# A change to a kernel

A Trainium2 kernel in raw Bass. Each change is traced through the code before it is run; then its result is given, and at the end why.

## The inputs

From the reference program:

~~~python
kernel_name = 'mk_gnn_preln_d1_gnn_r8_615f7c'
~~~

The reference program's inputs, by name, type and shape:

~~~text
x: float32 [1250, 768]
src: int32 [20000]
dst: int32 [20000]
edge_type_34: int32 [20000]
L0_gnn_W_rel: float32 [34, 768, 768]
L0_gnn_W_root: float32 [768, 768]
L0_gnn_b_rgcn: float32 [768]
L0_gnn_W_gcn: float32 [768, 768]
L0_gnn_b_gcn: float32 [768]
~~~

## The kernel

This version passes the check below. Parts that the changes do not touch are left out, as marked.

~~~python
import concourse.bass as bass
from concourse import mybir
from contextlib import ExitStack
def relational_gnn_kernel(
    nc: bass.Bass,
    x: bass.AP,
    src: bass.AP,
    dst: bass.AP,
    edge_type: bass.AP,
    W_rel: bass.AP,
    W_root: bass.AP,
    b_rgcn: bass.AP,
    W_gcn: bass.AP,
    b_gcn: bass.AP,
    out: bass.AP,
):
    f32, f32r, f16, i32 = mybir.dt.float32, mybir.dt.float32r, mybir.dt.float16, mybir.dt.int32
    ALU = mybir.AluOpType
    ACT = mybir.ActivationFunctionType
    AX = mybir.AxisListType
    P = 128
    N, D = x.shape
    E = src.shape[0]
    R = W_rel.shape[0]
    ND, NB = 125, 10
    EP, ET = 125, 160
    assert ND * NB == N and EP * ET == E
    RECIPROCAL = (1 << 20) // ND + 1
    assert N * RECIPROCAL < 1 << 24 and all(n * RECIPROCAL >> 20 == n // ND for n in range(N))
    KC = D // P
    HALF = D // 2
    BANK = 512
    G = R + NB
    MSG_TILES = (E + R * P) // P
    U = 6
    AGG_TILES = -(-((E + NB * (P - 1)) // P) // U) * U
    TW = 192
    assert MSG_TILES % 2 == 0 and max(MSG_TILES, AGG_TILES) < TW
    assert MSG_TILES * P + ET < 1 << 15
    LAYERS = R + 2
    WN = KC * D
    EPS = 1e-5
    EARLY = 2
    COLS = ET // (NB - EARLY)
    assert COLS * (NB - EARLY) == ET
    SURE_PAIRS = ET // 2
    assert 2 * SURE_PAIRS <= MSG_TILES and ET % 2 == 0 and (MSG_TILES - 2 * SURE_PAIRS) % NB == 0
    AGG_GROUPS = AGG_TILES // U
    SURE_GROUPS = -(-E // (U * P))
    LAYER, BLK, TOTAL, END = range(4)
    h_dram = nc.dram_tensor("h_rows", (N, D), f32, kind="Internal").ap()
    msg_dram = nc.dram_tensor("message_rows", (MSG_TILES * P, D), f32, kind="Internal").ap()
    inv_dram = nc.dram_tensor("inverse_counts", (N * R, 1), f32, kind="Internal").ap()
    xw_dram = nc.dram_tensor("xw_rows", (N, D), f32, kind="Internal").ap()
    def nodes(ap):
        return ap.rearrange("(b d) f -> d b f", b=NB)
    def weights(ap):
        return ap.rearrange("(c p) n -> p c n", c=KC)
    with ExitStack() as ctx:
        def sb(name, shape, dt):
            return ctx.enter_context(nc.sbuf_tensor(name, shape, dt))
        def sem(name):
            return ctx.enter_context(nc.semaphore(name))
        ring_at = -(-nc.sbuf_base // 32) * 32
        sb("ring_memory", [P, 5 * WN], f32)
        free_at = [ring_at + 8 * WN]
        def placed(name, shape, dt, size):
            here = free_at[0]
            free_at[0] += -(-size // 32) * 32
            assert free_at[0] <= ring_at + 16 * WN
            return nc.alloc_sbuf_tensor_at(name, shape, dt, offset=here)
        wr = nc.alloc_sbuf_tensor_at("w_ring", [P, 2, 2, KC, D], f32r, offset=ring_at)
        wraw = nc.alloc_sbuf_tensor_at("w_raw", [P, KC, D], f32, offset=ring_at + 16 * WN)
        rows6 = wraw
        xt = sb("x_nodes", [ND, NB, D], f32)
        acc = sb("acc", [ND, NB, D], f32)
        rows = [sb(f"h_gathered{u}", [P, D], f32) for u in range(2)]
        ahi = [sb(f"a_hi{u}", [P, KC, P], f32r) for u in range(2)]
        alo = [sb(f"a_lo{u}", [P, KC, P], f32r) for u in range(2)]
        ysb = [sb(f"y_out{u}", [P, D], f32) for u in range(2)]
        idx_src = sb("idx_src", [P, TW], i32)
        idx_cell = sb("idx_cell", [P, TW], i32)
        idx_msg = sb("idx_msg", [P, TW], i32)
        idx_xw = sb("idx_xw", [P, TW], i32)
        dloc = sb("dst_local", [P, TW], f32)
        ctrl = sb("ctrl", [1, 4, TW], i32)
        dinv = sb("dinv", [ND, NB], f32)
        degree = sb("degree_kept", [ND, NB], f32)
        ident = sb("identity", [P, P], f32)
        iota_i = sb("iota_i", [P, R * NB], i32)
        iota_f = sb("iota_f", [P, TW], f32)
        iota_h = sb("iota_h", [P, R * NB], f16)
        part_i = sb("part_i", [P, 1], i32)
        part_f = sb("part_f", [P, 1], f32)
        idxbuf = [sb(f"idxbuf{u}", [P, 1], i32) for u in range(U)]
        cellbuf = [sb(f"cellbuf{u}", [P, 1], i32) for u in range(2)]
        invbuf = [sb(f"invbuf{u}", [P, 1], f32) for u in range(2)]
        selector = [sb(f"selector{u}", [P, P], f32) for u in range(3)]
        psT = [ctx.enter_context(nc.psum_tensor(f"psT{u}", [P, 2 * BANK], f32)) for u in range(2)]
        psY = [ctx.enter_context(nc.psum_tensor(f"psY{u}", [P, 2 * BANK], f32)) for u in range(2)]
        def tview(u, m):
            return psT[u][:, 0:D].rearrange("p (c m) -> p c m", c=KC)[:, :, 0:m]
        def product_view(bank, m):
            return bank[0:m, :].rearrange("p (h n) -> p h n", h=2)[:, :, 0:HALF]
        def yview(u, m):
            return product_view(psY[u], m)
        def agg_psum(n):
            bank = (psY[0], psY[1], psT[0])[n]
            return bank[0:ND, :].rearrange("p (h n) -> p h n", h=2)[:, :, 0:HALF]
        def halves(ap):
            return ap.rearrange("p (h n) -> p h n", h=2)
        s_edges, s_x, s_bias = sem("edges_loaded"), sem("x_loaded"), sem("bias_loaded")
        s_iota = sem("iota_made")
        s_dve = sem("vector_step")
        s_zero, s_fill = sem("zero_rows_made"), sem("zero_rows_stored")
        s_stats, s_std, s_norm = sem("stats_ready"), sem("std_ready"), sem("norm_ready")
        s_h, s_hst = sem("h_ready"), sem("h_stored")
        s_pos, s_sums, s_ctrl = sem("places_ready"), sem("small_products_copied"), sem("control_table_ready")
        s_dp1, s_dist, s_hotd = sem("dst_numbers_ready"), sem("distances_ready"), sem("dst_in_block_onehots_ready")
        s_wload, s_whi, s_wlo = sem("w_loaded"), sem("w_hi_ready"), sem("w_lo_ready")
        s_dT, s_dhi, s_dlo = sem("dense_transposed"), sem("dense_hi"), sem("dense_lo")
        s_dprod, s_dev = sem("dense_product"), sem("dense_evacuated")
        s_sm_in, s_sm = sem("small_operand"), sem("small_product")
        s_hot, s_tab = sem("onehots_ready"), sem("onehots_used")
        s_hot2, s_tab2 = sem("dst_onehots_ready"), sem("dst_onehots_used")
        s_tables2 = sem("dst_tables_ready")
        s_inv, s_invst = sem("inverse_ready"), sem("inverse_stored")
        s_deg, s_sdeg = sem("degree_ready"), sem("sqrt_degree_ready")
        s_tables = sem("tables_ready")
        s_rowi, s_celli = sem("row_index_copied"), sem("cell_index_copied")
        s_xb, s_rb = sem("x_plus_bias"), sem("root_plus_bias")
        s_rows = [sem(f"rows_gathered{u}") for u in range(2)]
        s_invg = [sem(f"inverse_gathered{u}") for u in range(2)]
        s_T, s_hi, s_lo = sem("tile_transposed"), sem("tile_hi"), sem("tile_lo")
        s_prod, s_evac = sem("tile_product"), sem("tile_evacuated")
        s_yst = [sem(f"messages_stored{u}") for u in range(2)]
        s_g6 = [[sem(f"agg{ph}_gathered{u}") for u in range(U)] for ph in range(2)]
        s_ai = [sem(f"agg{ph}_index") for ph in range(2)]
        s_sel = [sem(f"agg{ph}_selector") for ph in range(2)]
        s_ap = [sem(f"agg{ph}_product") for ph in range(2)]
        s_aa = [sem(f"agg{ph}_added") for ph in range(2)]
        s_passed = sem("waits_passed")
        s_xw, s_xwst = sem("xw_ready"), sem("xw_stored")
        s_fin, s_out = sem("out_ready"), sem("out_stored")
        s_self = sem("start_sums_ready")
        prep = ctx.enter_context(ExitStack())
        def tmp(name, shape, dt):
            return prep.enter_context(nc.sbuf_tensor(name, shape, dt))
        edges_i = placed("edges_i", [EP, 3, ET], i32, 12 * ET)
        src_f, dst_f, rel_f, blk_f, dp1_f, cell_f = (
            placed(name, [EP, ET], f32, 4 * ET) for name in ("src_f", "dst_f", "rel_f", "blk_f", "dp1_f", "cell_f"))
        scan_at = free_at[0]
        scan = placed("group_scan", [EP, G * ET], mybir.dt.int16, 2 * G * ET)
        hot = placed("group_onehot", [EP, G, ET], mybir.dt.int16, 2 * G * ET)
        pos_at = free_at[0]
        pos_f = placed("pos_f", [EP, 2, ET], f32, 8 * ET)
        pos_i = placed("pos_i", [EP, 2, ET], i32, 8 * ET)
        DEEP = COLS // 2
        distance = rows[1][0:EP, :].bitcast(f16)[:, 0:DEEP * P].rearrange("p (k n) -> p k n", k=DEEP)
        lo_i = pos_f[:, :, :].bitcast(i32)
        lo_f = tmp("lo_f", [EP, 2, ET], f32)
        hi_f = tmp("hi_f", [EP, 2, ET], f32)
        edge_v = tmp("edge_values", [EP, 3, ET], f32)
        tot = tmp("totals", [EP, G], f32)
        tots = tmp("totals_scan", [EP, G], f32)
        delta = tmp("delta", [EP, G], f32)
        savec = tmp("first_column", [EP, G], f32)
        tri = tmp("tri", [P, P], f32)
        ones = tmp("ones", [P, P], f32)
        c128 = tmp("c128", [P, P], f32)
        mcol = tmp("mask_columns", [P, 8], f32)
        masks = tmp("masks", [G, 3, P], f32)
        ncol = tmp("group_sizes", [G, 4], f32)
        ncol_i = tmp("group_sizes_i", [G, 2], i32)
        sums = tmp("small_products", [1, 2, TW + 2 + NB], f32)
        upto = tmp("blocks_up_to", [G, NB], f32)
        tri_t = tmp("tri_tiles", [G, G], f32)
        cmpt = tmp("starts_compared", [G, 2, TW], f32)
        rel_t = tmp("rel_of_tile", [P, TW], f32)
        stats = tmp("bn_stats", [ND, 2, 6], f32)
        mv = tmp("mean_var", [ND, NB, 2], f32)
        nrm = tmp("norm", [ND, 3, NB], f32)
        brow, bgcn = ysb[0][0:ND, :], ysb[1][0:ND, :]
        free_at[0] = scan_at
        oh_d = placed("dst_onehots", [EP, 2, DEEP, P], f16, 4 * DEEP * P)
        oh_lo1 = [placed(f"oh_lo1{u}", [EP, P], f32, 4 * P) for u in range(DEEP)]
        oh_m1 = [placed(f"oh_m1{u}", [EP, MSG_TILES], f32, 4 * MSG_TILES) for u in range(DEEP)]
        oh_c = [placed(f"oh_c{u}", [EP, NB * R], f16, 2 * NB * R) for u in range(DEEP)]
        assert free_at[0] <= pos_at
        oh_lo2 = [tmp(f"oh_lo2{u}", [EP, P], f16) for u in range(2)]
        oh_m2 = [tmp(f"oh_m2{u}", [EP, 3, AGG_TILES], f16) for u in range(2)]
        word = tmp("table_words", [P, 5, TW], i32)
        cnt = tmp("cell_counts", [ND, NB, R], f32)
        inv = tmp("inverse", [ND, NB, R], f32)
        deg = tmp("degree", [ND, 3, NB], f32)
        block = ctx.enter_context(nc.Block())
        def first_pair(j):
            return isinstance(j, int) and j == 0
        def every_pair(eng, pair, between=None):
            pair(0)
            with eng.Fori(1, SURE_PAIRS) as j:
                pair(j)
            if between:
                between()
            total = tiles_done(eng)
            with eng.Fori(SURE_PAIRS, MSG_TILES // 2) as j:
                with eng.If(2 * j < total):
                    pair(j)
        def layer_of(eng, t):
            word = eng.value_load(ctrl[0:1, LAYER, bass.ds(t, 1)], min_val=0, max_val=4 * R - 1)
            return word // 4, (word // 2) % 2, word % 2
        def tiles_done(eng):
            return eng.value_load(ctrl[0:1, TOTAL, 0:1], min_val=2 * SURE_PAIRS, max_val=MSG_TILES)
        def later_groups(eng, group):
            with eng.Fori(1, SURE_GROUPS) as j:
                group(j)
            total = dst_tiles_done(eng)
            with eng.Fori(SURE_GROUPS, AGG_GROUPS) as j:
                with eng.If(U * j < total):
                    group(j)
        def dst_tiles_done(eng):
            return eng.value_load(ctrl[0:1, TOTAL, 1:2], min_val=U * SURE_GROUPS, max_val=AGG_TILES)
        def tiles_to_end(eng, b):
            if b == NB - 1:
                return dst_tiles_done(eng)
            return eng.value_load(ctrl[0:1, END, b:b + 1], min_val=1, max_val=AGG_TILES)
        @block.sync
        def _(sp):
            for n, a in enumerate((src, dst, edge_type)):
                sp.dma_start(edges_i[:, n, :], a.rearrange("(p t) -> p t", p=EP)).then_inc(s_edges, 16)
            sp.dma_start(xt[:, :, :], nodes(x)).then_inc(s_x, 16)
            sp.dma_start(wraw[:, :, :], weights(W_root)).then_inc(s_wload, 16)
            sp.dma_start(brow, b_rgcn.partition_broadcast(ND)).then_inc(s_bias, 16)
            sp.dma_start(bgcn, b_gcn.partition_broadcast(ND)).then_inc(s_bias, 16)
            def load_relation(r):
                sp.wait_ge(s_wlo, 2 * r + 2)
                sp.wait_ge(s_whi, 2 * r + 2)
                sp.dma_start(wraw[:, :, :],
                             W_rel[bass.ds(r, 1), :, :].rearrange("o (c p) n -> p (o c) n", c=KC)
                             ).then_inc(s_wload, 16)
            sp.wait_ge(s_hst, 16 * EARLY)
            load_relation(0)
            sp.wait_ge(s_zero, 1)
            part = (MSG_TILES - 2 * SURE_PAIRS) // NB * P
            spare = part * D // (P * P)
            for b in range(NB):
                sp.wait_ge(s_hst, 16 * (b + 1))
                at = 2 * SURE_PAIRS * P + b * part
                sp.dma_start(msg_dram[at:at + part, :].rearrange("r (k d) -> (r k) d", d=P)
                             .rearrange("(n p) d -> p n d", p=P),
                             selector[0][:, :].unsqueeze(1).broadcast_to((P, spare, P))).then_inc(s_fill, 16)
            with sp.Fori(1, R) as r:
                load_relation(r)
            sp.wait_ge(s_wlo, 2 * R + 2)
            sp.wait_ge(s_whi, 2 * R + 2)
            sp.dma_start(wraw[:, :, :], weights(W_gcn)).then_inc(s_wload, 16)
            for b in range(NB):
                sp.wait_ge(s_xw, b + 1)
                sp.dma_start(xw_dram[b * ND:(b + 1) * ND, :], acc[:, b, :]).then_inc(s_xwst, 16)
            for b in range(NB):
                sp.wait_ge(s_fin, b + 1)
                sp.dma_start(out[b * ND:(b + 1) * ND, :], acc[:, b, :]).then_inc(s_out, 16)
            sp.wait_ge(s_out, 16 * NB)
        @block.gpsimd
        def _(pool):
            nc.gpsimd.iota(iota_i[:, :], [[1, R * NB]], base=0, channel_multiplier=0).then_inc(s_iota, 1)
            nc.gpsimd.iota(part_i[:, :], [[0, 1]], base=0, channel_multiplier=1).then_inc(s_iota, 1)
            nc.gpsimd.memset(selector[0][:, :], 0.0).then_inc(s_zero, 1)
            for n in range(2):
                cs = slice(n * KC // 2, (n + 1) * KC // 2)
                pool.wait_ge(s_whi, n + 1)
                nc.gpsimd.tensor_tensor(wr[:, 0, 1, cs, :], wraw[:, cs, :], wr[:, 0, 0, cs, :].bitcast(f32),
                                        ALU.subtract).then_inc(s_wlo, 1)
            pool.wait_ge(s_bias, 32)
            for b in range(NB):
                pool.wait_ge(s_h, b + 1)
                nc.gpsimd.tensor_tensor(xt[:, b, :], xt[:, b, :], bgcn, ALU.add).then_inc(s_xb, 1)
                pool.wait_ge(s_dev, b + 1)
                nc.gpsimd.tensor_tensor(acc[:, b, :], acc[:, b, :], brow, ALU.add).then_inc(s_rb, 1)
            pool.wait_ge(s_tables, 1)
            pool.wait_ge(s_hst, 16 * NB)
            def gather_h(t, u):
                nc.gpsimd.tensor_copy(idxbuf[u][:, :], idx_src[:, bass.ds(t, 1)]).then_inc(s_rowi, 1)
                pool.wait_ge(s_rowi, t + 1)
                pool.sem_inc(s_passed)
                nc.gpsimd.indirect_dma_start(
                    rows[u][:, :], None, h_dram,
                    bass.IndirectOffsetOnAxis(idxbuf[u][:, 0:1], 0)).then_inc(s_rows[u], 16)
            def gather_inverse(t, u):
                nc.gpsimd.tensor_copy(cellbuf[u][:, :], idx_cell[:, bass.ds(t, 1)]).then_inc(s_celli, 1)
                pool.wait_ge(s_celli, t + 1)
                pool.sem_inc(s_passed)
                nc.gpsimd.indirect_dma_start(
                    invbuf[u][:, :], None, inv_dram,
                    bass.IndirectOffsetOnAxis(cellbuf[u][:, 0:1], 0)).then_inc(s_invg[u], 16)
            def pair(j):
                for u in range(2):
                    pool.wait_ge(s_T, 2 * j + (u + 1))
                    gather_h(2 * j + (u + 2), u)
                    if not first_pair(j):
                        pool.wait_ge(s_evac, 2 * j + (u - 1))
                        pool.sem_inc(s_passed)
                    gather_inverse(2 * j + u, u)
            for u in range(2):
                gather_h(u, u)
            pool.wait_ge(s_invst, 16)
            pool.wait_ge(s_fill, 16 * NB)
            every_pair(pool, pair)
            for ph, index, table in ((0, idx_msg, msg_dram), (1, idx_xw, xw_dram)):
                def copy_index(w, u):
                    nc.gpsimd.tensor_copy(idxbuf[u][:, :], index[:, bass.ds(w, 1)]).then_inc(s_ai[ph], 1)
                def gather_rows(w, u):
                    pool.wait_ge(s_ai[ph], w + 1)
                    pool.sem_inc(s_passed)
                    nc.gpsimd.indirect_dma_start(
                        rows6[:, u, :], None, table,
                        bass.IndirectOffsetOnAxis(idxbuf[u][:, 0:1], 0)).then_inc(s_g6[ph][u], 16)
                if ph == 0:
                    pool.wait_ge(s_tables2, 1)
                    for u in range(2):
                        pool.wait_ge(s_rows[u], tiles_done(pool) * 8 + 16)
                        pool.sem_inc(s_passed)
                else:
                    pool.wait_ge(s_ai[0], dst_tiles_done(pool) + 2)
                    pool.sem_inc(s_passed)
                copy_index(0, 0)
                copy_index(1, 1)
                if ph == 0:
                    for u in range(2):
                        pool.wait_ge(s_yst[u], tiles_done(pool) * 8)
                        pool.sem_inc(s_passed)
                    pool.wait_ge(s_whi, 2 * LAYERS)
                    pool.wait_ge(s_wlo, 2 * LAYERS)
                else:
                    pool.wait_ge(s_xwst, 16 * NB)
                for u in range(U):
                    gather_rows(u, u)
                    if u + 2 < U:
                        copy_index(u + 2, u + 2)
                def copy_ahead(j, u):
                    ahead = (u + 2) % U
                    pool.wait_ge(s_g6[ph][ahead], 16 * (j + (u + 2) // U))
                    pool.sem_inc(s_passed)
                    copy_index(U * j + (u + 2), ahead)
                copy_ahead(0, U - 2)
                copy_ahead(0, U - 1)
                def group(j):
                    for u in range(U):
                        pool.wait_ge(s_ap[ph], U * j + (u - U + 1))
                        gather_rows(U * j + u, u)
                        copy_ahead(j, u)
                later_groups(pool, group)
        @block.scalar
        def _(act):
            def split_hi(dest):
                for n in range(2):
                    cs = slice(n * KC // 2, (n + 1) * KC // 2)
                    nc.scalar.copy(dest(cs), wraw[:, cs, :]).then_inc(s_whi, 1)
            def distances(g):
                if not (isinstance(g, int) and g == 0):
                    act.wait_ge(s_hotd, g)
                for k in range(DEEP):
                    last = nc.scalar.activation(distance[:, k, :], iota_h[0:EP, 1:P + 1], ACT.Abs,
                                                bias=dp1_f[:, bass.ds(g * DEEP + k, 1)], scale=-1.0)
                last.then_inc(s_dist, 1)
            def in_block_onehots(g, half):
                act.wait_ge(s_dist, g + 1)
                nc.scalar.activation(oh_d[:, half, :, :], distance[:, :, :], ACT.Relu,
                                     bias=ones[0:EP, 0:1], scale=-1.0).then_inc(s_hotd, 1)
            act.wait_ge(s_dp1, 1)
            distances(0)
            act.wait_ge(s_wload, 16)
            split_hi(lambda cs: wr[:, 0, 0, cs, :])
            act.wait_ge(s_stats, 1)
            nc.scalar.activation(nrm[:, 0, :], nrm[:, 1, :], ACT.Sqrt).then_inc(s_std, 1)
            act.wait_ge(s_norm, 1)
            act.wait_ge(s_x, 16)
            def dense_hi(b, u):
                act.wait_ge(s_dT, b + 1)
                nc.scalar.copy(ahi[u][:, :, 0:ND], tview(0, ND)).then_inc(s_dhi, 1)
            def block_h(b):
                if not first_pair(b):
                    act.wait_ge(s_dT, b)
                    act.wait_ge(s_hst, 16 * b)
                nc.scalar.activation(rows[0][0:ND, :].unsqueeze(1), xt[:, bass.ds(b, 1), :], ACT.Relu,
                                     bias=nrm[:, 2, bass.ds(b, 1)],
                                     scale=nrm[:, 1, bass.ds(b, 1)]).then_inc(s_h, 1)
                act.wait_ge(s_h, b + 1)
                act.dma_start(h_dram[bass.ds(b * ND, ND), :], rows[0][0:ND, :]).then_inc(s_hst, 16)
            def root_out(b, bank):
                act.wait_ge(s_dprod, b + 1)
                nc.scalar.activation(acc[:, bass.ds(b, 1), :].rearrange("p o (h n) -> p (o h) n", h=2),
                                     product_view(bank, ND), ACT.Copy).then_inc(s_dev, 1)
            for b in range(EARLY):
                block_h(b)
                dense_hi(b, b)
            for b in range(EARLY):
                root_out(b, psT[1])
            def second_half(b):
                k = b - EARLY
                dense_hi(b, 0)
                if not (isinstance(k, int) and k == 0):
                    act.wait_ge(s_tab, k * COLS)
                distances(2 * k + 1)
                in_block_onehots(2 * k + 1, 1)
            def first_half(b):
                k = b - EARLY
                block_h(b)
                act.wait_ge(s_tab, k * COLS - DEEP)
                distances(2 * k)
                in_block_onehots(2 * k, 0)
                root_out(b - 1, psY[0])
            block_h(EARLY)
            act.wait_ge(s_pos, 1)
            in_block_onehots(0, 0)
            second_half(EARLY)
            with act.Fori(EARLY + 1, NB) as b:
                first_half(b)
                second_half(b)
            root_out(NB - 1, psY[0])
            act.wait_ge(s_wload, 32)
            act.wait_ge(s_tab, ET)
            split_hi(lambda cs: wr[:, 1, 0, cs, :])
            act.wait_ge(s_ctrl, 1)
            def tile_hi(t, u):
                act.wait_ge(s_T, t + 1)
                nc.scalar.copy(ahi[u][:, :, :], tview(0, P)).then_inc(s_hi, 1)
            def split_next_hi(t, very_first):
                rel, slot, first = layer_of(act, t)
                with act.If(first == 1):
                    if not very_first:
                        act.wait_ge(s_prod, t)
                    act.wait_ge(s_wload, rel * 16 + 48)
                    split_hi(lambda cs: wr[:, bass.ds(1 - slot, 1), 0, cs, :].rearrange("p o c n -> p (o c) n"))
            def tile_out(t, u, j):
                act.wait_ge(s_prod, t + 1)
                act.wait_ge(s_invg[u], 16 * j + 16)
                if not first_pair(j):
                    act.wait_ge(s_yst[u], 16 * j)
                nc.scalar.activation(halves(ysb[u][:, :]), yview(u, P), ACT.Copy,
                                     scale=invbuf[u][:, 0:1]).then_inc(s_evac, 1)
                act.wait_ge(s_evac, t + 1)
                act.dma_start(msg_dram[bass.ds(t * P, P), :], ysb[u][:, :]).then_inc(s_yst[u], 16)
            def pair(j):
                for u in range(2):
                    if not (first_pair(j) and u == 0):
                        act.wait_ge(s_prod, 2 * j + u)
                    tile_hi(2 * j + (u + 1), 1 - u)
                    split_next_hi(2 * j + u, first_pair(j) and u == 0)
                    tile_out(2 * j + u, u, j)
            tile_hi(0, 0)
            act.wait_ge(s_inv, 1)
            act.dma_start(inv_dram.rearrange("(b d r) o -> d b (r o)", b=NB, r=R),
                          inv[:, :, :]).then_inc(s_invst, 16)
            act.wait_ge(s_deg, 1)
            nc.scalar.activation(deg[:, 1, :], deg[:, 0, :], ACT.Sqrt).then_inc(s_sdeg, 1)
            every_pair(act, pair)
            def gcn_out(b):
                act.wait_ge(s_dprod, NB + b + 1)
                nc.scalar.activation(halves(acc[:, b, :]), yview(b % 2, ND), ACT.Copy,
                                     scale=dinv[:, b:b + 1]).then_inc(s_xw, 1)
            for b in range(NB):
                act.wait_ge(s_dT, NB + b + 1)
                if b >= 2:
                    act.wait_ge(s_dprod, NB + b - 1)
                nc.scalar.copy(ahi[b % 2][:, :, 0:ND], tview(1, ND)).then_inc(s_dhi, 1)
                if b:
                    gcn_out(b - 1)
            gcn_out(NB - 1)
            act.wait_ge(s_xwst, 16 * NB)
            for b in range(NB):
                act.wait_ge(s_aa[1], tiles_to_end(act, b))
                act.sem_inc(s_passed)
                nc.scalar.mul(acc[:, b, :], xt[:, b, :], dinv[:, b:b + 1]).then_inc(s_fin, 1)
        @block.vector
        def _(dve):
            chain = [0]
            V = nc.vector
            def step(ins):
                chain[0] += 1
                ins.then_inc(s_dve, 1)
                dve.wait_ge(s_dve, chain[0])
            def inverse_sqrt(y, v, root, t):
                step(V.reciprocal(root, root))
                step(V.tensor_tensor(t, root, root, ALU.mult))
                step(V.scalar_tensor_tensor(t, t, -0.5, v, ALU.mult, ALU.mult))
                step(V.tensor_scalar(t, t, 1.5, None, ALU.add))
                step(V.tensor_tensor(y, root, t, ALU.mult))
            dve.wait_ge(s_iota, 2)
            V.tensor_copy(part_f[:, :], part_i[:, :])
            V.tensor_copy(iota_h[:, :], iota_i[:, :])
            V.memset(ones[:, :], 1.0)
            V.memset(c128[:, :], float(P))
            step(V.tensor_copy(iota_f[:, :], iota_i[:, 0:TW]))
            V.tensor_scalar(tri[:, :], iota_f[:, 0:P], part_f[:, 0:1], None, ALU.is_gt)
            V.tensor_scalar(mcol[:, 0:1], part_f[:, :], 1.0, None, ALU.is_ge)
            V.tensor_scalar(mcol[:, 1:2], part_f[:, :], float(R), None, ALU.is_lt)
            V.tensor_scalar(mcol[:, 2:3], part_f[:, :], float(R + 1), None, ALU.is_ge)
            V.tensor_scalar(mcol[:, 5:6], part_f[:, :], float(R), None, ALU.is_ge)
            step(V.tensor_scalar(ident[:, :], iota_f[:, 0:P], part_f[:, 0:1], None, ALU.is_equal))
            V.tensor_scalar(masks[:, 0, :], ones[0:G, :], mcol[0:G, 0:1], mcol[0:G, 1:2], ALU.mult, ALU.mult)
            V.tensor_scalar(masks[:, 1, :], ones[0:G, :], mcol[0:G, 1:2], None, ALU.mult)
            V.tensor_scalar(masks[:, 2, :], ones[0:G, :], mcol[0:G, 2:3], None, ALU.mult)
            step(V.tensor_scalar(upto[:, :], tri[0:G, R + 1:R + 1 + NB], mcol[0:G, 5:6], None, ALU.mult))
            def split_lo(dest, layer2):
                for n in range(2):
                    cs = slice(n * KC // 2, (n + 1) * KC // 2)
                    dve.wait_ge(s_whi, layer2 + (n + 1))
                    if not isinstance(layer2, int):
                        dve.sem_inc(s_passed)
                    V.tensor_tensor(dest(1, cs), wraw[:, cs, :], dest(0, cs).bitcast(f32),
                                    ALU.subtract).then_inc(s_wlo, 1)
            def edges_to_float():
                dve.wait_ge(s_edges, 48)
                V.tensor_copy(src_f[:, :], edges_i[:, 0, :])
                V.tensor_copy(dst_f[:, :], edges_i[:, 1, :])
                step(V.tensor_copy(rel_f[:, :], edges_i[:, 2, :]))
            def node_block():
                step(V.tensor_scalar(pos_i[:, 0, :], dst_f[:, :], float(RECIPROCAL), None, ALU.mult))
                step(V.tensor_scalar(pos_i[:, 0, :], pos_i[:, 0, :], 20, None, ALU.arith_shift_right))
                step(V.tensor_copy(blk_f[:, :], pos_i[:, 0, :]))
                step(V.scalar_tensor_tensor(dp1_f[:, :], blk_f[:, :], -float(ND), dst_f[:, :],
                                            ALU.mult, ALU.add))
                V.scalar_tensor_tensor(cell_f[:, :], blk_f[:, :], float(R), rel_f[:, :], ALU.mult, ALU.add)
                step(V.tensor_scalar(dp1_f[:, :], dp1_f[:, :], 1.0, None, ALU.add))
                step(V.tensor_copy(edge_v[:, 2, :], src_f[:, :]))
                V.scalar_tensor_tensor(src_f[:, :], src_f[:, :], 2048.0, dst_f[:, :],
                                       ALU.mult, ALU.add).then_inc(s_dp1, 1)
            def dense_lo(b):
                dve.wait_ge(s_dhi, b + 1)
                u = b if isinstance(b, int) and b < EARLY else 0
                V.tensor_tensor(alo[u][:, :, 0:ND], tview(0, ND), ahi[u][:, :, 0:ND].bitcast(f32),
                                ALU.subtract).then_inc(s_dlo, 1)
            def relation_onehot():
                step(V.tensor_tensor(hot[:, 0:R, :], rel_f[:, :].unsqueeze(1).broadcast_to((EP, R, ET)),
                                     iota_f[0:EP, 0:R].unsqueeze(2).broadcast_to((EP, R, ET)), ALU.is_equal))
            def block_onehot():
                step(V.tensor_tensor(hot[:, R:G, :], blk_f[:, :].unsqueeze(1).broadcast_to((EP, NB, ET)),
                                     iota_f[0:EP, 0:NB].unsqueeze(2).broadcast_to((EP, NB, ET)), ALU.is_equal))
            def totals():
                part, width = hot, ET
                part3 = scan[:, :].rearrange("p (g t) -> p g t", g=G)
                while width % 2 == 0 and width > ET // 8:
                    width //= 2
                    step(V.tensor_tensor(part3[:, :, 0:width], part[:, :, 0:width],
                                         part[:, :, width:2 * width], ALU.add))
                    part = part3
                step(V.tensor_reduce(tot[:, :], part3[:, :, 0:width], AX.X, ALU.add))
                step(V.tensor_tensor_scan(tots[:, :], tot[:, :], tot[:, :], 0.0, ALU.add, ALU.max))
# ... lines 550 to 592 left out
            def sum_groups(at, n, out):
                odd = []
                while n > 1:
                    if n % 2:
                        odd.append(at + n - 1)
                    n //= 2
                    step(V.tensor_tensor(scan3[:, at:at + n, :], scan3[:, at:at + n, :],
                                         scan3[:, at + n:at + 2 * n, :], ALU.add))
                assert len(odd) == 1
                step(V.tensor_tensor(out, scan3[:, at, :], scan3[:, odd[0], :], ALU.add))
# ... lines 603 to 622 left out
            def onehots(c, u):
                def col(a):
                    return a[:, bass.ds(c, 1)]
                V.tensor_scalar(oh_lo1[u][:, :], iota_f[0:EP, 0:P], col(lo_f[:, 0, :]), None, ALU.is_equal)
                V.tensor_scalar(oh_m1[u][:, :], iota_f[0:EP, 0:MSG_TILES], col(hi_f[:, 0, :]),
                                col(src_f[:, :]), ALU.is_equal, ALU.mult)
                V.tensor_scalar(oh_c[u][:, :], iota_h[0:EP, :], col(cell_f[:, :]), None,
                                ALU.is_equal).then_inc(s_hot, 1)
            AHEAD = 3
# ... lines 632 to 637 left out
            def dst_onehots(c, u):
                def col(a):
                    return a[:, bass.ds(c, 1)]
                V.tensor_scalar(oh_lo2[u][:, :], iota_h[0:EP, 0:P], col(lo_f[:, 1, :]), None, ALU.is_equal)
                for n in range(3):
                    last = V.tensor_scalar(oh_m2[u][:, n, :], iota_h[0:EP, 0:AGG_TILES], col(hi_f[:, 1, :]),
                                           col(edge_v[:, n, :]), ALU.is_equal, ALU.mult)
                last.then_inc(s_hot2, 1)
            def root_block(b, peeled):
                for i in range(COLS):
                    c = (b - EARLY) * COLS + i
                    if not (peeled and i < DEEP):
                        dve.wait_ge(s_tab, (b - EARLY) * COLS + (i - DEEP + 1))
                    if not (peeled and i < AHEAD):
                        onehots(c, i % DEEP)
                    if i == 7:
                        dense_lo(b)
            root_block(EARLY, True)
            with dve.Fori(EARLY + 1, NB) as b:
                root_block(b, False)
            V.tensor_copy(ctrl[0:1, BLK, :], sums[0:1, 1, 0:TW])
# ... lines 659 to 663 left out
            step(V.tensor_scalar(ctrl[0:1, TOTAL, 0:1], sums[0:1, 1, TW:TW + 1], 1.0,
                                 float(2 * SURE_PAIRS), ALU.add, ALU.max))
            step(V.tensor_scalar(ctrl[0:1, TOTAL, 0:1], ctrl[0:1, TOTAL, 0:1], 1, 1,
                                 ALU.arith_shift_right, ALU.logical_shift_left))
            V.tensor_scalar(ctrl[0:1, END, 0:NB], sums[0:1, 1, TW + 2:TW + 2 + NB], 1.0, None,
                            ALU.max)
            step(V.tensor_scalar(tots[0:1, 0:AGG_GROUPS], iota_f[0:1, 0:AGG_GROUPS], float(U), None, ALU.mult))
            step(V.tensor_scalar(tots[0:1, 0:AGG_GROUPS], tots[0:1, 0:AGG_GROUPS], sums[0:1, 1, TW + 1:TW + 2],
                                 None, ALU.is_lt))
            step(V.tensor_reduce(savec[0:1, 1:2], tots[0:1, 0:AGG_GROUPS], AX.X, ALU.add))
            V.tensor_scalar(ctrl[0:1, TOTAL, 1:2], savec[0:1, 1:2], float(U), float(U * SURE_GROUPS),
                            ALU.mult, ALU.max).then_inc(s_ctrl, 1)
            for a in (idx_src, idx_cell, idx_msg, idx_xw):
                V.memset(a[:, :], 0)
            step(V.memset(dloc[:, :], -1.0))
            dve.wait_ge(s_tab, ET)
            M = MSG_TILES
            step(V.tensor_copy(word[:, 0, 0:M], psT[1][:, 0:M]))
            V.tensor_scalar(idx_src[:, 0:M], word[:, 0, 0:M], 11, None, ALU.arith_shift_right).then_inc(s_tables, 1)
            step(V.tensor_scalar(word[:, 1, 0:M], word[:, 0, 0:M], 2047, None, ALU.bitwise_and))
            V.scalar_tensor_tensor(idx_cell[:, 0:M], word[:, 1, 0:M], float(R), rel_t[:, 0:M],
                                   ALU.mult, ALU.add)
            split_lo(lambda part, cs: wr[:, 1, part, cs, :], 2)
            def tile_lo(t, u):
                dve.wait_ge(s_hi, t + 1)
                V.tensor_tensor(alo[u][:, :, :], tview(0, P), ahi[u][:, :, :].bitcast(f32),
                                ALU.subtract).then_inc(s_lo, 1)
            def split_next_lo(t):
                rel, slot, first = layer_of(dve, t)
                with dve.If(first == 1):
                    split_lo(lambda part, cs: wr[:, bass.ds(1 - slot, 1), part, cs, :]
                             .rearrange("p o c n -> p (o c) n"), 2 * rel + 4)
            columns = [True]
            def pair(j):
                for u in range(2):
                    tile_lo(2 * j + (u + 1), 1 - u)
                    if columns[0]:
                        if not first_pair(j):
                            dve.wait_ge(s_tab2, 2 * j + (u - 1))
                        dst_onehots(2 * j + u, u)
                    split_next_lo(2 * j + u)
            def unpack():
                columns[0] = False
                A = AGG_TILES
# ... lines 708 to 724 left out
            V.reciprocal(inv[:, :, :], inv[:, :, :]).then_inc(s_inv, 1)
            every_pair(dve, pair, unpack)
            def aggregate(ph, into):
                def select(w, u):
                    V.tensor_scalar(selector[u][:, :], iota_f[:, 0:P], dloc[:, bass.ds(w, 1)], None,
                                    ALU.is_equal).then_inc(s_sel[ph], 1)
                def add(w, u):
                    blk = dve.value_load(ctrl[0:1, BLK, bass.ds(w, 1)], min_val=0, max_val=NB - 1)
                    dve.wait_ge(s_ap[ph], w + 1)
                    if not (isinstance(w, int) and w == 0):
                        dve.wait_ge(s_aa[ph], w)
                    sums = into[:, bass.ds(blk, 1), :].rearrange("p o (h n) -> p (o h) n", h=2)
                    V.tensor_tensor(sums, agg_psum(u), sums, ALU.add).then_inc(s_aa[ph], 1)
                select(0, 0)
                select(1, 1)
                for w in range(U):
                    select(w + 2, (w + 2) % 3)
                    add(w, w % 3)
                def group(j):
                    for u in range(U):
                        select(U * j + (u + 2), (u + 2) % 3)
                        add(U * j + u, u % 3)
                later_groups(dve, group)
            dve.wait_ge(s_rb, NB)
            dve.wait_ge(s_fill, 16 * NB)
            aggregate(0, acc)
            step(V.tensor_tensor(deg[:, 1, :], degree[:, :], dinv[:, :], ALU.mult))
            def sums_start(b):
                dve.wait_ge(s_xw, b + 1)
                V.scalar_tensor_tensor(xt[:, b, :], xt[:, b, :], deg[:, 1, b:b + 1], acc[:, b, :],
                                       ALU.mult, ALU.add).then_inc(s_self, 1)
            dve.wait_ge(s_xb, NB)
            for b in range(NB):
                dve.wait_ge(s_dhi, NB + b + 1)
# ... lines 759 to 767 left out
        def _(pe):
            mm = nc.tensor.matmul
            def transpose_block(source, u):
                for c in range(KC):
                    last = nc.tensor.transpose(tview(u, ND)[:, c, :], source[:, c * P:(c + 1) * P],
                                               ident[0:ND, 0:ND])
                last.then_inc(s_dT, 1)
            def product(a, m, w_hi, w_lo, bank, hs=(0, 1)):
                for h in hs:
                    o = bank[0:m, h * BANK:h * BANK + HALF]
                    for c in range(KC):
                        hi, lo = ahi[a][:, c, 0:m], alo[a][:, c, 0:m]
                        mm(o, hi, w_hi(c, h), start=(c == 0), stop=False)
                        mm(o, hi, w_lo(c, h), start=False, stop=False)
                        last = mm(o, lo, w_hi(c, h), start=False, stop=(c == KC - 1))
                return last
            def static_w(slot, part):
                return lambda c, h: wr[:, slot, part, c, h * HALF:(h + 1) * HALF]
# ... lines 786 to 792 left out
            for b in range(EARLY):
# ... lines 794 to 796 left out
                if b == 0:
                    pe.wait_ge(s_wlo, 2)
                else:
                    pe.wait_ge(s_dev, b)
                product(b, ND, static_w(0, 0), static_w(0, 1), psT[1]).then_inc(s_dprod, 1)
# ... lines 802 to 811 left out
            def move(k, i, start):
                pe.wait_ge(s_hot, k * COLS + (i + 1))
                u = i % DEEP
                if u == 0:
                    pe.wait_ge(s_hotd, 2 * k + (i // DEEP + 1))
                mm(psT[1][:, 0:MSG_TILES], oh_lo1[u][:, :], oh_m1[u][:, :], start=start, stop=False,
                   skip_group_check=True)
                mm(psT[1][:, BANK:BANK + NB * R], oh_d[:, i // DEEP, u, :], oh_c[u][:, :], start=start,
                   stop=False, skip_group_check=True).then_inc(s_tab, 1)
# ... lines 821 to 835 left out
            root_block(EARLY, True)
            with pe.Fori(EARLY + 1, NB) as b:
                root_block(b, False)
            def dst_move(c, u, start, stop):
                pe.wait_ge(s_hot2, c + 1)
                mm(psT[1][:, 0:3 * AGG_TILES], oh_lo2[u][:, :],
                   oh_m2[u][:, :, :].rearrange("p v t -> p (v t)"), start=start, stop=stop,
                   skip_group_check=True).then_inc(s_tab2, 1)
            def tile_transpose(t, u, count):
                pe.wait_ge(s_rows[u], 16 * count)
                for c in range(KC):
                    last = nc.tensor.transpose(tview(0, P)[:, c, :], rows[u][:, c * P:(c + 1) * P], ident[:, :])
                last.then_inc(s_T, 1)
            def tile_product(t, u):
                rel, slot, _ = layer_of(pe, t)
                pe.wait_ge(s_wlo, 2 * rel + 4)
                part = [wr[:, bass.ds(slot, 1), k, :, :].rearrange("p o c n -> p (o c) n") for k in range(2)]
                product(u, P, lambda c, h: part[0][:, c, h * HALF:(h + 1) * HALF],
                        lambda c, h: part[1][:, c, h * HALF:(h + 1) * HALF], psY[u]).then_inc(s_prod, 1)
            columns = [True]
            def pair(j):
                for u in range(2):
                    pe.wait_ge(s_lo, 2 * j + (u + 1))
                    tile_transpose(2 * j + (u + 1), 1 - u, j + (1 + u))
                    if not first_pair(j):
                        pe.wait_ge(s_evac, 2 * j + (u - 1))
                    tile_product(2 * j + u, u)
                    if columns[0]:
                        dst_move(2 * j + u, u, first_pair(j) and u == 0, False)
            def columns_done():
                columns[0] = False
            pe.wait_ge(s_tables, 1)
            tile_transpose(0, 0, 1)
            every_pair(pe, pair, columns_done)
            pe.wait_ge(s_evac, tiles_done(pe))
            def aggregate(ph):
                def sums(w, u, count):
                    pe.wait_ge(s_sel[ph], w + 1)
                    pe.wait_ge(s_g6[ph][u], 16 * count)
                    for h in range(2):
                        last = mm(agg_psum(u % 3)[:, h, :], selector[u % 3][:, 0:ND],
                                  rows6[:, u, :][:, h * HALF:(h + 1) * HALF], start=True, stop=True)
                    last.then_inc(s_ap[ph], 1)
                for u in range(U):
                    if u >= 3:
                        pe.wait_ge(s_aa[ph], u - 2)
                    sums(u, u, 1)
                def group(j):
                    for u in range(U):
                        pe.wait_ge(s_aa[ph], U * j + (u - 2))
                        sums(U * j + u, u, j + 1)
                later_groups(pe, group)
            aggregate(0)
            slot = (R + 1) % 2
            pe.wait_ge(s_aa[0], tiles_to_end(pe, 0))
            transpose_block(acc[:, 0, :], 1)
            pe.wait_ge(s_aa[0], dst_tiles_done(pe))
            for b in range(NB):
                pe.wait_ge(s_dlo, NB + b + 1)
# ... lines 895 to 901 left out
_INS = ['x', 'src', 'dst', 'edge_type_34', 'L0_gnn_W_rel', 'L0_gnn_W_root', 'L0_gnn_b_rgcn', 'L0_gnn_W_gcn',
        'L0_gnn_b_gcn']
_OUTS = [((1250, 768), 'float32')]
def kernel(**inputs):
# ... lines 906 to 911 left out
    for name in _INS:
        a = _np.ascontiguousarray(inputs[name])
        arrays[f"in_{name}_dram"] = a
        args.append(nc.dram_tensor(f"in_{name}_dram", a.shape, _mybir.dt.from_np(a.dtype), kind="ExternalInput").ap())
    for i, (shape, dtype) in enumerate(_OUTS):
        dt = _mybir.dt.from_np(_np.dtype(dtype))
        args.append(nc.dram_tensor(f"out_{i}_dram", shape, dt, kind="ExternalOutput").ap())
# ... lines 919 to 923 left out
~~~

## The check

Each version is built for the chip and then run in the instruction-level simulator with its race detector on. The run must end, and the outputs must be finite and agree with the reference within bounds. A version can fail by a data race, a semaphore race, a deadlock, NaN or inf, wrong values, a read of memory that it has not written, or a refusal by the build. The simulator fills memory that was never written with NaN and refuses most reads of bytes that still belong to an earlier tile.

## Change 1, to the kernel above

~~~diff
--- before.py
+++ after.py
@@ -92,8 +92,6 @@
         iota_h = sb("iota_h", [P, R * NB], f16)
         part_i = sb("part_i", [P, 1], i32)
         part_f = sb("part_f", [P, 1], f32)
-        idxbuf = [sb(f"idxbuf{u}", [P, 1], i32) for u in range(U)]
-        cellbuf = [sb(f"cellbuf{u}", [P, 1], i32) for u in range(2)]
         invbuf = [sb(f"invbuf{u}", [P, 1], f32) for u in range(2)]
         selector = [sb(f"selector{u}", [P, P], f32) for u in range(3)]
         psT = [ctx.enter_context(nc.psum_tensor(f"psT{u}", [P, 2 * BANK], f32)) for u in range(2)]
@@ -127,7 +125,6 @@
         s_inv, s_invst = sem("inverse_ready"), sem("inverse_stored")
         s_deg, s_sdeg = sem("degree_ready"), sem("sqrt_degree_ready")
         s_tables = sem("tables_ready")
-        s_rowi, s_celli = sem("row_index_copied"), sem("cell_index_copied")
         s_xb, s_rb = sem("x_plus_bias"), sem("root_plus_bias")
         s_rows = [sem(f"rows_gathered{u}") for u in range(2)]
         s_invg = [sem(f"inverse_gathered{u}") for u in range(2)]
@@ -135,7 +132,6 @@
         s_prod, s_evac = sem("tile_product"), sem("tile_evacuated")
         s_yst = [sem(f"messages_stored{u}") for u in range(2)]
         s_g6 = [[sem(f"agg{ph}_gathered{u}") for u in range(U)] for ph in range(2)]
-        s_ai = [sem(f"agg{ph}_index") for ph in range(2)]
         s_sel = [sem(f"agg{ph}_selector") for ph in range(2)]
         s_ap = [sem(f"agg{ph}_product") for ph in range(2)]
         s_aa = [sem(f"agg{ph}_added") for ph in range(2)]
@@ -280,76 +276,58 @@
             pool.wait_ge(s_tables, 1)
             pool.wait_ge(s_hst, 16 * NB)
             def gather_h(t, u):
-                nc.gpsimd.tensor_copy(idxbuf[u][:, :], idx_src[:, bass.ds(t, 1)]).then_inc(s_rowi, 1)
-                pool.wait_ge(s_rowi, t + 1)
-                pool.sem_inc(s_passed)
                 nc.gpsimd.indirect_dma_start(
                     rows[u][:, :], None, h_dram,
-                    bass.IndirectOffsetOnAxis(idxbuf[u][:, 0:1], 0)).then_inc(s_rows[u], 16)
+                    bass.IndirectOffsetOnAxis(idx_src[:, t:t + 1], 0)).then_inc(s_rows[u], 16)
             def gather_inverse(t, u):
-                nc.gpsimd.tensor_copy(cellbuf[u][:, :], idx_cell[:, bass.ds(t, 1)]).then_inc(s_celli, 1)
-                pool.wait_ge(s_celli, t + 1)
-                pool.sem_inc(s_passed)
                 nc.gpsimd.indirect_dma_start(
                     invbuf[u][:, :], None, inv_dram,
-                    bass.IndirectOffsetOnAxis(cellbuf[u][:, 0:1], 0)).then_inc(s_invg[u], 16)
+                    bass.IndirectOffsetOnAxis(idx_cell[:, t:t + 1], 0)).then_inc(s_invg[u], 16)
             def pair(j):
                 for u in range(2):
                     pool.wait_ge(s_T, 2 * j + (u + 1))
                     gather_h(2 * j + (u + 2), u)
                     if not first_pair(j):
                         pool.wait_ge(s_evac, 2 * j + (u - 1))
-                        pool.sem_inc(s_passed)
                     gather_inverse(2 * j + u, u)
             for u in range(2):
                 gather_h(u, u)
             pool.wait_ge(s_invst, 16)
             pool.wait_ge(s_fill, 16 * NB)
-            every_pair(pool, pair)
+            for j in range(SURE_PAIRS):
+                pair(j)
+            total = tiles_done(pool)
+            for j in range(SURE_PAIRS, MSG_TILES // 2):
+                with pool.If(2 * j < total):
+                    pair(j)
             for ph, index, table in ((0, idx_msg, msg_dram), (1, idx_xw, xw_dram)):
-                def copy_index(w, u):
-                    nc.gpsimd.tensor_copy(idxbuf[u][:, :], index[:, bass.ds(w, 1)]).then_inc(s_ai[ph], 1)
                 def gather_rows(w, u):
-                    pool.wait_ge(s_ai[ph], w + 1)
-                    pool.sem_inc(s_passed)
                     nc.gpsimd.indirect_dma_start(
                         rows6[:, u, :], None, table,
-                        bass.IndirectOffsetOnAxis(idxbuf[u][:, 0:1], 0)).then_inc(s_g6[ph][u], 16)
+                        bass.IndirectOffsetOnAxis(index[:, w:w + 1], 0)).then_inc(s_g6[ph][u], 16)
+                def group(j):
+                    for u in range(U):
+                        pool.wait_ge(s_ap[ph], U * j + (u - U + 1))
+                        gather_rows(U * j + u, u)
                 if ph == 0:
                     pool.wait_ge(s_tables2, 1)
-                    for u in range(2):
-                        pool.wait_ge(s_rows[u], tiles_done(pool) * 8 + 16)
-                        pool.sem_inc(s_passed)
-                else:
-                    pool.wait_ge(s_ai[0], dst_tiles_done(pool) + 2)
-                    pool.sem_inc(s_passed)
-                copy_index(0, 0)
-                copy_index(1, 1)
-                if ph == 0:
                     for u in range(2):
                         pool.wait_ge(s_yst[u], tiles_done(pool) * 8)
                         pool.sem_inc(s_passed)
                     pool.wait_ge(s_whi, 2 * LAYERS)
                     pool.wait_ge(s_wlo, 2 * LAYERS)
                 else:
+                    pool.wait_ge(s_ap[0], dst_tiles_done(pool))
+                    pool.sem_inc(s_passed)
                     pool.wait_ge(s_xwst, 16 * NB)
                 for u in range(U):
                     gather_rows(u, u)
-                    if u + 2 < U:
-                        copy_index(u + 2, u + 2)
-                def copy_ahead(j, u):
-                    ahead = (u + 2) % U
-                    pool.wait_ge(s_g6[ph][ahead], 16 * (j + (u + 2) // U))
-                    pool.sem_inc(s_passed)
-                    copy_index(U * j + (u + 2), ahead)
-                copy_ahead(0, U - 2)
-                copy_ahead(0, U - 1)
-                def group(j):
-                    for u in range(U):
-                        pool.wait_ge(s_ap[ph], U * j + (u - U + 1))
-                        gather_rows(U * j + u, u)
-                        copy_ahead(j, u)
-                later_groups(pool, group)
+                for j in range(1, SURE_GROUPS):
+                    group(j)
+                dst_total = dst_tiles_done(pool)
+                for j in range(SURE_GROUPS, AGG_GROUPS):
+                    with pool.If(U * j < dst_total):
+                        group(j)
         @block.scalar
         def _(act):
             def split_hi(dest):
~~~

### Trace

1. The diff, hunk by hunk.
 - Buffers: `idxbuf` (6 of [P,1] i32) and `cellbuf` (2) are removed.
 - Semaphores: `s_rowi`, `s_celli` and the two `s_ai` are removed.
 - `gather_h` and `gather_inverse`: the Pool copy, its wait and `sem_inc(s_passed)` go. Offsets become `idx_src[:, t:t + 1]` and `idx_cell[:, t:t + 1]`.
 - `pair`: `sem_inc(s_passed)` after the `s_evac` wait goes. `every_pair` becomes Python loops with `pool.If`.
 - `gather_rows`: offset `index[:, w:w + 1]`; the `s_ai` wait goes. `group` moves up and loses `copy_ahead`.
 - Phase heads: the `s_rows[u]` wait goes in phase 0. In phase 1 `s_ai[0]` is replaced by `s_ap[0]` at `dst_tiles_done(pool)`. `later_groups` becomes Python loops with `pool.If`.

2. Constants. N is 1250, D is 768, KC is 6 and E is 20000. The input name `edge_type_34` suggests R = 34: MSG_TILES = (20000 + 4352) // 128 = 190, and 190 - 160 = 30 is divisible by NB, as the assert requires. `iota_i[:, 0:TW]` needs R*NB >= 192, which 340 meets. AGG_TILES is 166 rounded up to a multiple of 6, 168; AGG_GROUPS is 28 and SURE_GROUPS is 27. SURE_PAIRS is 80.

3. Are the static column indices in bounds? Last pair: j = 94, so `gather_h(2 * j + (u + 2), u)` takes t = 190 and 191, inside TW = 192. `gather_inverse` reaches 189. `gather_rows` reaches 6*27+5 = 167. Columns 190 and 191 of `idx_src` are not filled by the `0:M` write, but `V.memset(a[:, :], 0)` covers all 192, so they gather row 0 of `h_dram`. No access leaves its tensor.

4. Are the offset operands written before the DMA reads them? For `idx_src`, the memset and then the `arith_shift_right` into `0:M` stand on the Vector queue, which the Trainium skill's ScalarE/VectorE/GpSimdE queue rule calls strict FIFO; between them stand a `step(...)` wait on the later `dloc` memset and another after the copy into `word`. The final write increments `s_tables`, and Pool has `pool.wait_ge(s_tables, 1)`. For `idx_cell`, the write comes after `s_tables`, so that semaphore does not cover it. The chain is the Vector queue up to `s_inv`, then `act.wait_ge(s_inv, 1)` and the store that increments `s_invst`, then `pool.wait_ge(s_invst, 16)` before the first `pair`. A `step` does not follow the `idx_cell` write directly, yet later Vector work and the `s_inv` increment do. `idx_msg` and `idx_xw` depend on `s_tables2`, whose increment is in the left-out part of `unpack`; Pool keeps its wait on that semaphore before the first direct read.

5. Could an index column be overwritten while a gather still reads it? The removed buffers were recycled, so `s_rowi`, `s_ai`, `s_g6[ph][ahead]` and the phase-0 `s_rows` wait guarded their reuse. Here every gather has a column of its own, and no printed line writes `idx_src` or `idx_cell` after their table is made. `unpack` is partly left out, but its tables are separated from Pool by `s_tables2`. The recycling guards have no remaining object.

6. Are the data destinations still protected? For `rows[u]`, `pool.wait_ge(s_T, 2 * j + (u + 1))` says tile 2j+u was transposed out. At j = 0, u = 0 it waits for 1 and then gathers tile 2; at j = 40, u = 1 it waits for 82 and gathers tile 83; at j = 94, u = 1 it waits for 190. For `invbuf[u]`, j = 1, u = 0 waits `s_evac` >= 1, meaning tile 0 has been scaled, then gathers tile 2's inverse. At j = 94, u = 1 the value is 188, meaning tiles 0 to 187, and slot 1 last held tile 187. Each slot has one DMA in flight per semaphore, because the consumer's wait precedes the release. That agrees with the DMA page's advice of one semaphore per in-flight slot.

7. What lost its only `wait_ge`? PE transposes one tile ahead, so with total T it waits for tile T in `rows[0]`: `s_rows[0]` reaches 8*T+16. Tile T+1 is gathered into `rows[1]`, and with the phase-0 wait gone no `wait_ge` on `s_rows[1]` reaches its count. Does anything touch `rows[1]` later? The aliased `distance` is finished before the first gather, since `s_tables` follows `s_tab` = ET. Aggregation uses `rows6`, which is `wraw`. The printed GCN code uses `acc`, `xt`, `ahi` and `psY`. The gather reads `h_dram`, which is not rewritten. A dangling load remains, with no conflicting access on a printed line. A check on unwaited DMAs at the end would be a residual risk.

8. Phase 0 of `rows6`. Before the first six gathers, Pool still waits `s_yst[u]` at T*8 for each u (T/2 stores of 16), and `s_whi` and `s_wlo` at 2*LAYERS, so the W_gcn load and both split readers are done with `wraw`. `s_fill` was waited earlier. In `group(1)`, u = 0 waits `s_ap` >= 6+0-5 = 1, the product of w = 0, which last read slot 0. The last trip, j = 27, u = 5, waits for 162, meaning w = 161, slot 5. These match.

9. Phase 1. `pool.wait_ge(s_ap[0], dst_tiles_done(pool))`: PE increments `s_ap[0]` 6 times, then 6 per group, giving 162 or 168, equal to the loaded total. The wait can be met and proves all phase-0 reads of `rows6` finished. `s_xwst` at 160 then gives complete `xw_dram`. PE's phase-0 products do not depend on this wait, so no cycle forms.

10. Do the branch counts agree with the other engines? `every_pair` elsewhere runs j = 0 to 79, then 80 to 94 under `2 * j < total`; the Python loops do the same. `later_groups` runs 1 to 26, then 27 if `U * j < total`; same again. `2 * j < total` now has an int on the left, so Python uses the reflected comparison of the loaded value, an ordinary expression.

11. What did the removed `sem_inc(s_passed)` protect? No printed line waits on `s_passed`. It stood after waits with register values in loops; those waits are now constants. The register-valued waits that remain, on `s_yst` and `s_ap[0]`, keep it. No printed line refers to the removed semaphores or buffers.

12. Is the strided offset operand legal? It is a [128,1] int32 SBUF column with partition in dim 0 and a 4-byte aligned start, t*4 bytes into the row. The alignment and dim-0 rules on the SBUF page are satisfied. Space only shrinks.

13. Weighing. The riskiest new access is the gather reading `idx_cell` directly, closed by `pool.wait_ge(s_invst, 16)` through `s_inv`. The weakest spot is the unwaited last gather into `rows[1]`, which no printed line conflicts with. The forecast is a pass.

Verdict before the run: it passes the check (chance of passing: 81 in 100).

### Result

The version failed with a data race.

~~~text
RaceCondition: Single-core race (core 0)
WRITE(y_out0) without proper synchronization with prior op READ(y_out0) which is Pool instruction #30, but this WRITE is only synchronized with Pool instructions through #10.
Prior Instruction I-239 :  PL TensorTensor wait:S[dense_evacuated]>=10 out=[dt.float32@acc_set+6912:[[7680, 125], [1, 768]]] in=[dt.float32@acc_set+6912:[[7680, 125], [1, 768]], dt.float32@y_out0_set:[[768, 125], [1, 768]]] op=AluOpType.add  update:S[root_plus_bias]++1
Current Instruction I-3567 : ACT Activation wait:S[inverse_gathered0]>=16 out=[dt.float32@y_out0_set:[[768, 128], [1, 768]]] in=[dt.float32@psY0_set:[[1024, 128], [512, 2], [1, 384]], 0, dt.float32@invbuf0_set:[[1, 128], [1, 1]], 0] func=ActivationFunctionType.Copy  update:S[tile_evacuated]++1
~~~

## Trying a fix

The message sets Pool's `acc` add, which reads `y_out0` as `brow` (Pool instruction #30), against ACT's `tile_out` write of `ysb[0]`, ordered only after Pool #10. ACT waits on `s_invg[0]`, but an issued gather does not show that earlier Pool compute has finished. Before the change, Pool copied each index after these adds and waited on `s_rowi` and `s_celli`; being in queue order, those waits also covered the adds. Deleting `pool.wait_ge(s_rowi, t + 1)` and `pool.wait_ge(s_celli, t + 1)` removed that link. `bgcn` in `ysb[1]`, read by the `xt` add, has the same slip. A repair must make Pool see both adds complete before its first gather: `s_xb` and `s_rb` at NB. Waiting there covers every later gather.

~~~diff
--- before.py
+++ after.py
@@ -274,4 +274,6 @@
                 pool.wait_ge(s_dev, b + 1)
                 nc.gpsimd.tensor_tensor(acc[:, b, :], acc[:, b, :], brow, ALU.add).then_inc(s_rb, 1)
+            pool.wait_ge(s_xb, NB)
+            pool.wait_ge(s_rb, NB)
             pool.wait_ge(s_tables, 1)
             pool.wait_ge(s_hst, 16 * NB)
~~~

Each semaphore gets exactly NB = 10 increments, all from Pool adds already queued, so both waits can be met without a cycle and leave no increment uncounted. Every gather then follows both adds, and its completion carries that order to ACT before either `ysb` buffer is written. The remaining risk is a later race hidden by this stop, chiefly around the unwaited last gather into `rows[1]` or in left-out lines; no printed line conflicts, so a pass is likely. Chance of passing: 85 in 100.

The patched version passed the check.

The run confirms that the patched version, not run on a chip, passes with Pool's two completion waits. They cure the fault and keep the direct offsets. They also order the first two `h_dram` gathers after the adds, which those gathers do not need; the kernel before the change had that order too. The "must" of the try is too strong. The waits could also stand after `pool.wait_ge(s_invst, 16)`, before any gather that increments `s_invg`, and by the printed code ACT waits on both semaphores before its first `tile_out` would order both `ysb` writes too. No run shows that the `s_xb` wait is needed beside the `s_rb` wait.

## Why change 1 failed

A DMA's full semaphore count proves that its own transfer has landed and carries what its issuing engine had waited for; Pool compute still in flight is not part of that. The waits on Pool's own later copies supplied this proof.

On a chip (not run) whether the ordering is absent too is open; the Trainium skill's GPSIMD page says completion does not hold back the next Pool instruction. Many operations lie between add and write, so actual harm is unclear.

The trace in hindsight. The forecast was wrong. Step 5 closed with "The recycling guards have no remaining object", counting `s_rowi` and `s_ai` among the guards of buffer reuse and leaving out `s_celli`. In the printed code the `s_rowi` wait, and the `s_ai` wait in `gather_rows`, order a gather after the copy of its own index, which is not reuse. The step did not ask what else a wait on Pool's own completed copy proved. Step 6 checked `rows[u]` and `invbuf[u]` as destinations but did not visit `ysb`, the output of `tile_out`. Step 11 says of the waits beside `s_passed` that they "are now constants"; that holds for `s_evac`, but the waits on `s_rowi`, `s_celli` and `s_ai` were deleted.

The printed line `brow, bgcn = ysb[0][0:ND, :], ysb[1][0:ND, :]` shows the alias, and the Pool loop shows the readers. Listing the printed waiters of `s_rb` and `s_xb` gives `dve.wait_ge(s_rb, NB)` and `dve.wait_ge(s_xb, NB)`, both after the Vector engine's `every_pair`. ACT had no such wait before `tile_out`.

Step 13 therefore ranked the wrong access as riskiest. The unwaited last gather into `rows[1]` of step 7 was not reported; the patched version leaves it in place and passed. The destination counts in steps 6 and 8 hold.

To carry over. When a change removes an engine's wait on its own compute before it issues a DMA, list every earlier read and write of that engine that the wait also covered, aliases included, and check that each later access which conflicts with one of them, a write or a read, is still ordered after it.
